# A change to a kernel

A Trainium2 kernel in raw Bass. Each change is traced through the code before it is run; then its result is given, and at the end why.

## The inputs

The reference program's inputs, by name, type and shape:

~~~text
L0_attn_x: float32 [4, 1024, 128]
L0_attn_Wq: float32 [128, 1024]
L0_attn_bq: float32 [1024]
L0_attn_Wk: float32 [128, 1024]
L0_attn_bk: float32 [1024]
L0_attn_Wv: float32 [128, 1024]
L0_attn_bv: float32 [1024]
L0_attn_Wo: float32 [1024, 128]
L0_attn_bo: float32 [128]
L0_ffn_gate_w: float32 [8, 128]
L0_ffn_expert_bias: float32 [8]
L0_ffn_w_up: float32 [8, 512, 128]
L0_ffn_w_down: float32 [8, 128, 512]
~~~

## The kernel

This version passes the check below. Parts that the changes do not touch are left out, as marked.

~~~python
from contextlib import ExitStack
import numpy as np
import concourse.bass as bass
from concourse import mybir
P = 128
B, T, D = 4, 1024, 128
NTOK = B * T
NTILE = NTOK // P
TPB = 4
BLK = TPB * P
NBLK = NTOK // BLK
E, I, TOPK = 8, 512, 2
# ... lines 13 to 41 left out
W_UP, W_DOWN, W_QKV, W_OUT = range(4)
# ... lines 43 to 74 left out
def build(nc, d):
    with ExitStack() as ctx:
# ... lines 77 to 82 left out
        xnh = xsrc[:, 0:NTOK].rearrange("p (t d) -> p t d", d=D)
# ... lines 84 to 101 left out
        gate_sb = sb("gate_sb", [P, E])
# ... lines 103 to 109 left out
        ident = sb("ident", [P, P])
# ... lines 111 to 120 left out
        s_y = sb("s_y", [P, 1])
# ... lines 122 to 132 left out
        gcol = sb("gcol", [P, 6, NTILE])
# ... lines 134 to 136 left out
        w12 = sb("w12", [P, 2, NTILE])
# ... lines 138 to 174 left out
        arena_a = sb("arena_a", [P, 4096])
        arena_b = sb("arena_b", [P, 4096])
        arena_c = sb("arena_c", [P, 7520])
        def carve(arena):
            at = [0]
            def take(n, dt=F32):
# ... lines 181 to 183 left out
                assert at[0] <= arena.shape[1], at[0]
# ... lines 185 to 190 left out
        first_xT32 = [take(BLK) for _ in range(NBLK)]
# ... lines 192 to 195 left out
        take = carve(arena_b)
# ... lines 197 to 200 left out
        take = carve(arena_b)
# ... lines 202 to 205 left out
        yl = [arena[:, i * 2 * BLK:(i + 1) * 2 * BLK].rearrange("p (t c d) -> p t c d", c=2, d=D)
              for arena in (arena_a, arena_c) for i in range(4)]
        TAIL = ((0, 1), (1, 3), (3, 5), (5, 7), (7, 8))
        take = carve(arena_a)
        q_trig = [take(BLK) for _ in range(2)]
        q_hi, q_lo = take(2 * BLK, F16), take(2 * BLK, F16)
        k_trig = take(TPB * 2 * P)
        bias_rows = take(2 * HD, F16).rearrange("p (j f) -> p j f", j=2)
        take = carve(arena_b)
        q_relu = [take(BLK) for _ in range(2)]
        k_relu = take(BLK)
        probs = take(2 * BLK)
        probs_hi, probs_lo = take(2 * BLK, F16), take(2 * BLK, F16)
        take = carve(arena_c)
        k_hi, k_lo = take(TPB * 2 * P, F16), take(TPB * 2 * P, F16)
        v_hi, v_lo = (take(TPB * 2 * VZ, F16).rearrange("p (c h f) -> p (c h) f", c=TPB, h=2) for _ in range(2))
        o32 = take(BLK).rearrange("p (c h f) -> p c h f", c=TPB, h=2)
        oT = take(2 * BLK, F16)
        s_pref = take((TPB - 1) * 2 * VZ)
        s_hi, s_lo = take(TPB * 2 * VZ, F16), take(TPB * 2 * VZ, F16)
        s_run = take((UPB + 1) * NHP * 2 * VZ).rearrange("p (u n f) -> p u n f", u=UPB + 1, n=NHP)
# ... lines 227 to 233 stand in the diff
        ps_y = [bank[2][:, 1, 0:2 * D], bank[3][:, 0, 0:2 * D]]
        ps_tr = bank[3][:, 1, :]
        ps_so = bank[0]
        ps_st = bank[1]
        ps_pj = [bank[2][:, 0, :], bank[2][:, 1, :]]
        ps_op = bank[3][:, 0, :]
        in_x = [sem("in_x0"), sem("in_x1")]
        in_up, in_dn, in_att = sem("in_up"), sem("in_dn"), sem("in_att")
        in_const, in_tab = sem("in_const"), sem("in_tab")
        out_done = sem("out_done")
        zeroed = sem("zeroed")
        bias_zeroed = sem("bias_zeroed")
        const_ready = sem("const_ready")
        first_stats, first_mean, first_var, first_rstd, first_norm, first_tr, first_hi = (
            sem(f"first_{n}") for n in "stats mean var rstd norm tr hi".split())
        max_part, max_all = sem("max_part"), sem("max_all")
        scale_step = sem("scale_step")
        scale_ready = sem("scale_ready")
# ... lines 252 to 254 left out
        ln_read, ln_mean, ln_step, ln_rstd, ln_norm = (sem(f"ln_{n}") for n in "read mean step rstd norm".split())
        ln_tr, ln_hi, ln_lo = (sem(n) for n in ("ln_tr", "ln_hi", "ln_lo"))
        gate_mm, gate_read = sem("gate_mm"), sem("gate_read")
        gate_step, gate_exp, gate_in = sem("gate_step"), sem("gate_exp"), sem("gate_in")
# ... lines 259 to 294 left out
        HALF = NTILE // 2
        TPI = 8
        def first_ln_stats(v, half):
            v.wait_ge(in_x[half], 16)
            for t in range(half * HALF, (half + 1) * HALF):
# ... lines 300 to 302 left out
            for t in range(half * HALF, (half + 1) * HALF):
# ... lines 304 to 306 left out
            tiles = slice(half * HALF, (half + 1) * HALF)
            nc.vector.tensor_scalar(first_var4[:, tiles], first_mv[:, tiles, 1], LN_EPS, 4.0, ALU.add, ALU.mult
                                    ).then_inc(first_var, 1)
        def first_ln_power(g, half):
            g.wait_ge(first_var, half + 1)
            tiles = slice(half * HALF, (half + 1) * HALF)
            nc.gpsimd.tensor_tensor(first_rstdh[:, tiles], first_var4[:, tiles], minus_half[:, tiles], ALU.pow
                                    ).then_inc(first_rstd, 1)
        def first_sum(g, half):
            g.wait_ge(first_norm, (NBLK // 2) * (half + 1))
            tiles = slice(half * HALF, (half + 1) * HALF)
            nc.gpsimd.tensor_tensor(x_tok[:, tiles, :], x_tok[:, tiles, :], xnh[:, tiles, :], ALU.add
                                    ).then_inc(f["x_sum"], 1)
        def first_ln_apply(v, half):
            v.wait_ge(first_rstd, half + 1)
            with v.Fori(half * HALF // TPI, (half + 1) * HALF // TPI) as i:
                for t in range(TPI):
                    tile = bass.ds(i * TPI + t, 1)
                    op = nc.vector.tensor_scalar(
                        xnh[:, tile, :].rearrange("p a d -> p (a d)"), x_tok[:, tile, :].rearrange("p a d -> p (a d)"),
                        first_mv[:, tile, 0:1].rearrange("p a s -> p (a s)"), first_rstdh[:, tile],
                        ALU.subtract, ALU.mult)
                    if t % TPB == TPB - 1:
# ... lines 330 to 352 stand in the diff
            nc.vector.scalar_tensor_tensor(
                logits[:, bass.ds(n * TPB, TPB), :], ps[:, 0:TPB * E].rearrange("p (t e) -> p t e", t=TPB), scale,
                gbias[:].unsqueeze(1).to_broadcast([P, TPB, E]), ALU.mult, ALU.add).then_inc(gate_read, 1)
        EARLY = NBLK // 2
        LN_ORDER = [(0, n) for n in range(EARLY)]
        for n in range(EARLY):
            LN_ORDER += [(1, n), (0, EARLY + n)]
        LN_ORDER += [(1, n) for n in range(EARLY, NBLK)]
        def turn(r, n):
            return LN_ORDER.index((r, n))
        def ln_stats(v, r, n):
            for t in range(TPB):
                i = nc.vector.bn_stats(st6[:, t, :], tile_of(x_tok, n, t))
            i.then_inc(ln_read, 1)
            v.wait_ge(ln_read, turn(r, n) + 1)
            at_least(v, ln_rstd, turn(r, n))
# ... lines 369 to 403 left out
        def ln_transpose(pe, r, n):
            pe.wait_ge(ln_norm, turn(r, n) + 1)
            for t in range(TPB):
                i = nc.tensor.transpose(ps_tr[:, t * P:(t + 1) * P], xn_new[:, t, :], ident[:])
            i.then_inc(ln_tr, 1)
        def ln_copy(act, r, n):
            if turn(r, n):
                r_was, n_was = LN_ORDER[turn(r, n) - 1]
                if r_was:
                    act.wait_ge(gate_mm, NBLK + n_was + 1)
# ... lines 414 to 444 left out
        def gate_product(pe, n):
            pe.wait_ge(ln_hi, turn(1, n) + 2)
            for t in range(TPB):
                i = nc.tensor.matmul(ps_tr[:, t * E:(t + 1) * E], xT32[:, t * P:(t + 1) * P], gate_sb[:],
                                     start=True, stop=True)
            i.then_inc(gate_mm, 1)
        def gate_logits(v, r, n):
            v.wait_ge(gate_mm, r * NBLK + n + 1)
            read_logits(v, n, ps_tr)
        GATE_BEFORE = (0, 1, 3, 5, 7, 9, 11, 13, 15, 17)
        GATE_STEPS = 19
        GATE_PIECES = 10
        GATE_AFTER = (EARLY, NBLK, NBLK + 4, NBLK + 6, NBLK + 8)
        def gate_tiles(i):
            if i < 2:
                return slice(i * HALF, (i + 1) * HALF), HALF
            at, count, _ = GROUPS[i - 2]
            return slice(at, at + count), count
        def mask_of(i):
            return rt_mask[:].rearrange("p e t -> p (e t)")[:, 0:E * gate_tiles(i)[1]]
        def gating(v, i, j):
# ... lines 466 to 472 stand in the diff
                v.wait_ge(gate_step, step[0])
            def col(c):
                return gcol[:, c, tiles]
            def wide(c):
                return col(c).unsqueeze(2).to_broadcast([P, T, E])
            if j == 0:
                v.wait_ge(gate_read, GATE_AFTER[i])
                then(nc.vector.tensor_reduce(col(0), lg, AX_X, ALU.max))
                nc.vector.tensor_tensor(gt_, lg, wide(0), ALU.subtract).then_inc(gate_in, 1)
            elif j == 1:
                v.wait_ge(gate_exp, i + 1)
                then(nc.vector.tensor_reduce(col(0), gw_, AX_X, ALU.add))
                then(nc.vector.reciprocal(col(1), col(0)))
            elif j == 2:
                then(nc.vector.tensor_tensor(gw_, gw_, wide(1), ALU.mult))
                then(nc.vector.tensor_reduce(col(2), gw_, AX_X, ALU.max))
            elif j == 3:
                then(nc.vector.tensor_tensor(gt_, gw_, wide(2), ALU.is_equal))
                then(nc.vector.tensor_tensor(gt_, gt_, ranks, ALU.mult))
            elif j == 4:
                then(nc.vector.tensor_reduce(col(3), gt_, AX_X, ALU.max))
                then(nc.vector.tensor_tensor(gs, gt_, wide(3), ALU.is_equal))
            elif j == 5:
                then(nc.vector.scalar_tensor_tensor(gt_, gs, -2.0, gw_, ALU.mult, ALU.add))
                then(nc.vector.tensor_reduce(col(4), gt_, AX_X, ALU.max))
            elif j == 6:
                then(nc.vector.tensor_tensor(gt_, gt_, wide(4), ALU.is_equal))
                then(nc.vector.tensor_tensor(gt_, gt_, ranks, ALU.mult))
            elif j == 7:
                then(nc.vector.tensor_reduce(col(3), gt_, AX_X, ALU.max))
                then(nc.vector.tensor_tensor(gt_, gt_, wide(3), ALU.is_equal))
            elif j == 8:
# ... lines 505 to 523 stand in the diff
            nc.scalar.activation(gw[:, tiles, :], gt[:, tiles, :], ACT.Exp).then_inc(gate_exp, 1)
        def route_product(pe, i):
            pe.wait_ge(mask_ready, i + 1)
            if i:
                pe.wait_ge(route_read, i)
            mask, n = mask_of(i), E * gate_tiles(i)[1]
            nc.tensor.matmul(ps_tr[:, 0:n], below_b[:], mask, start=True, stop=True)
            nc.tensor.matmul(ps_tr[:, n:2 * n], ones_b[:], mask, start=True, stop=True).then_inc(route_mm, 1)
        ROUTE_STEPS = 16
        def route(v, i):
            half = i % 2
            tiles = slice(half * HALF, (half + 1) * HALF)
            step = [ROUTE_STEPS * i]
            def then(ins):
                ins.then_inc(route_step, 1)
                step[0] += 1
                v.wait_ge(route_step, step[0])
            def flat(t3):
                return t3[:].rearrange("p e t -> p (e t)")
            v.wait_ge(route_mm, i + 1)
            then(nc.vector.tensor_copy(flat(rt_tot), ps_tr[:, P:2 * P]))
            then(nc.vector.tensor_tensor_scan(flat(rt_incl), flat(keep), flat(rt_tot), 0.0, ALU.mult, ALU.add))
            nc.vector.tensor_scalar(rt_int[:], rt_incl[:, :, HALF - 1], float(2 * P - 1), None, ALU.add)
            nc.vector.tensor_tensor(flat(rt_base), flat(rt_incl), ps_tr[:, 0:P], ALU.add).then_inc(route_read, 1)
            v.wait_ge(route_read, i + 1)
            nc.vector.tensor_tensor(flat(rt_base), flat(rt_base), flat(rt_tot), ALU.subtract)
            then(nc.vector.tensor_scalar(rt_int[:], rt_int[:], 0x0FFFFF00, None, ALU.bitwise_and))
            then(nc.vector.tensor_copy(rt_pad[:], rt_int[:]))
            then(nc.vector.tensor_tensor_scan(rt_end[:], ones8[:], rt_pad[:], 0.0, ALU.mult, ALU.add))
            then(nc.vector.tensor_tensor(rt_pad[:], rt_end[:], rt_pad[:], ALU.subtract))
            then(nc.vector.tensor_tensor(rt_base[:], rt_base[:], rt_pad[:].unsqueeze(2).to_broadcast([P, E, HALF]),
                                         ALU.add))
            for choice, picked in enumerate((gsel, gt)):
                then(nc.vector.tensor_tensor(rt_prod[:], picked[:, tiles, :], rt_base[:].rearrange("p e t -> p t e"),
                                             ALU.mult))
                then(nc.vector.tensor_reduce(rt_slot[:, choice, :], rt_prod[:], AX_X, ALU.add))
            then(nc.vector.tensor_copy(slot_idx[:, half, :, :], rt_slot[:]))
            reached = arena_wide
            then(nc.vector.tensor_tensor(reached, slot_tile[:].unsqueeze(2).to_broadcast([P, NTABLE, E]),
                                         rt_end[:].unsqueeze(1).to_broadcast([P, NTABLE, E]), ALU.is_ge))
            then(nc.vector.tensor_reduce(rt_tile[:], reached, AX_X, ALU.add))
            then(nc.vector.scalar_tensor_tensor(rt_tile[:], rt_tile[:], float(E - 1), digit[:], ALU.min, ALU.mult))
            then(nc.vector.tensor_reduce(rt_pack[:], rt_tile[:].rearrange("p (g u) -> p g u", u=8), AX_X, ALU.add))
            nc.vector.tensor_copy(tile_e[:, half, :], rt_pack[:]).then_inc(route_done, 1)
            assert step[0] == ROUTE_STEPS * (i + 1), step[0]
        SLOT_STEPS = (0, 9, 31, 52)
        def route_next(v, g):
            tiles, T = gate_tiles(g + 2)
            n = E * T
            step = [SLOT_STEPS[g]]
            def then(ins):
                ins.then_inc(slot_step, 1)
                step[0] += 1
                v.wait_ge(slot_step, step[0])
# ... lines 578 to 587 left out
            then(nc.vector.tensor_tensor_scan(flat(rt_incl), flat(keep) if T == HALF else keep8, flat(rt_tot), 0.0,
# ... lines 589 to 595 left out
            for choice, picked in enumerate((gsel, gt)):
                then(nc.vector.tensor_tensor(rt_prod[:, 0:T, :], picked[:, tiles, :],
                                             by_e(rt_base).rearrange("p e t -> p t e"), ALU.mult))
                then(nc.vector.tensor_reduce(rt_slot[:, choice, 0:T], rt_prod[:, 0:T, :], AX_X, ALU.add))
            nc.vector.tensor_copy(slot_idx2[:, :, tiles], rt_slot[:, :, 0:T]).then_inc(slots_done, 1)
# ... lines 601 to 636 left out
            assert step[0] == SLOT_STEPS[g + 1], (g, step[0])
# ... lines 638 to 649 left out
        for group, steps, more in ((0, [(5, hp) for hp in range(2, 8)] + [(6, hp) for hp in range(8)],
# ... lines 651 to 653 left out
            for step in steps:
                behind = 2 if step in more else 1
                SCATTER[step] = group, range(part, part + 1), range(part + 1, part + 1 + behind)
                part += 1 + behind
            assert part == 2 * GROUPS[group][1]
        def stored(g, slot):
            return 16 * len([x for x in range(g) if x % 3 == slot])
        def split_high(act, i):
            half = i % 2
            act.wait_ge(first_norm, (NBLK // 2) * (half + 1))
            nc.scalar.activation(xhl[:, half, :, 0:D], xnh[:, half * HALF:(half + 1) * HALF, :], ACT.Copy, scale=XSCALE
                                 ).then_inc(xhl_hi, 1)
        def split_low(v, i):
            half = i % 2
            v.wait_ge(xhl_hi, i + 1)
            nc.vector.scalar_tensor_tensor(xhl[:, half, :, D:2 * D], xnh[:, half * HALF:(half + 1) * HALF, :], XSCALE,
                                           xhl[:, half, :, 0:D], ALU.mult, ALU.subtract).then_inc(xhl_lo, 1)
        def scatter(g, i, tiles):
            half, k = i % 2, i // 2
            if tiles[0] == 0:
                g.wait_ge(xhl_lo, i + 1)
                g.wait_ge(route_done, i + 1)
                if k == 0:
                    g.wait_ge(xs_zero[half], 16)
            for t in tiles:
                for choice in range(2):
                    nc.gpsimd.indirect_dma_start(
                        d["xs"][half], bass.IndirectOffsetOnAxis(slot_idx[:, half, choice, t:t + 1], axis=0),
                        xhl[:, half, t, :], None).then_inc(scat[half], 16)
        def rows_of(q):
            if EARLY <= q < NBLK:
# ... lines 685 to 724 left out
        def combine_first(v, q, tile0):
# ... lines 726 to 728 left out
            for t in range(TPB):
                i = nc.vector.tensor_scalar(zt[:, t, :], rows_of(q)[:, t, 0, :], w12[:, 0, tile0 + t:tile0 + t + 1], None,
                                            ALU.mult)
            i.then_inc(f["comb_mul"], 1)
        def combine_second(v, q, tile0):
            v.wait_ge(f["comb_mul"], q + 1)
            for t in range(TPB):
                i = nc.vector.scalar_tensor_tensor(zt[:, t, :], rows_of(q)[:, t, 1, :], w12[:, 1, tile0 + t:tile0 + t + 1],
# ... lines 737 to 748 left out
        def finish_apply(v, q):
            tiles = slice((q % 8) * TPB, (q % 8 + 1) * TPB)
            if q < EARLY:
# ... lines 752 to 758 left out
            nc.vector.tensor_tensor(x_tok[:, tiles, :], x_tok[:, tiles, :], zt[:], ALU.add).then_inc(f["fin_x"], 1)
# ... lines 760 to 766 left out
        def ffn_pe(pe, k):
# ... lines 768 to 787 left out
                    nc.tensor.matmul(dst, w_hi, x_hi, start=True, stop=False)
                    nc.tensor.matmul(dst, w_hi, x_lo, start=False, stop=False)
                    i = nc.tensor.matmul(dst, w_lo, x_hi, start=False, stop=True)
                i.then_inc(f["up_done"], 1)
            def down(G, at_e):
                pe.wait_ge(f["lo_done"], G + 1)
                if G > 1:
                    pe.wait_ge(f["y_used"], G - 1)
                for c in range(CH):
                    w_hi, w_lo = (w[:, bass.ds(at_e + c * D, D)] for w in (flat_dn_hi, flat_dn_lo))
                    for s in range(2):
                        dst = ps_y[G % 2][:, s * D:(s + 1) * D]
                        cols = slice((2 * c + s) * P, (2 * c + s + 1) * P)
                        hi, lo = h_hi[G % 4][:, cols], h_lo[G % 4][:, cols]
                        nc.tensor.matmul(dst, hi, w_hi, start=(c + s == 0), stop=False, skip_group_check=True)
                        nc.tensor.matmul(dst, lo, w_hi, start=False, stop=False, skip_group_check=True)
# ... lines 804 to 810 stand in the diff
                pe.wait_ge(route_read, 3)
            was = ()
            for i in (2 * k, 2 * k + 1):
                pe.wait_ge(route_done, i + 1)
                packs = [pe.value_load(tile_e[0:1, i % 2, g:g + 1], min_val=0, max_val=2 ** 24 - 1) for g in range(3)]
                if not was:
                    turn_in(NPAIR * i)
                    turn_in(NPAIR * i + 1)
                for p in range(turns(k, i)):
                    G = NPAIR * i + p
                    if p < NPAIR:
                        up(G, expert_at(packs, p))
                    if 2 <= p < NPAIR + 2:
                        down(G - 2, expert_at(packs, p - 2))
                    elif was and p < 2:
                        down(G - 2, expert_at(was, NPAIR + p - 2))
# ... lines 827 to 832 left out
                    if k and i % 2 == 0:
# ... lines 834 to 837 left out
                        if p == 6:
                            pe.wait_ge(gate_read, 2 * NBLK)
                            route_product(pe, 3)
                if runs_on(k, i):
                    was = packs
        def ffn_act(act, k):
            for i in (2 * k, 2 * k + 1):
                for p in range(PAIRS_AND_MORE if i % 2 else NPAIR):
# ... lines 846 to 857 left out
                    if k and i % 2 == 0:
                        if p == 2:
                            ln_copy(act, 1, NBLK - 1)
                        if p == 4:
                            gating_exp(act, 3)
        def ffn_dve(v, k):
# ... lines 864 to 872 left out
            def take_y(G):
                v.wait_ge(f["down_done"], G + 1)
                if G > 2:
                    v.wait_ge(out_ys[G % 3], 16 * (G // 3))
                nc.vector.tensor_copy(y_sb[G % 3].rearrange("p s f -> p (s f)"), ps_y[G % 2]).then_inc(f["y_used"], 1)
            for i in (2 * k, 2 * k + 1):
                joined = i % 2 and runs_on(k, i - 1)
                if not joined:
                    copy_in(NPAIR * i)
                    copy_in(NPAIR * i + 1)
                for p in range(turns(k, i)):
                    G, q = NPAIR * i + p, 4 * (i - 1)
                    if 2 <= p < NPAIR + 2 or (joined and p < 2):
                        take_y(G - 2)
                    if p < NPAIR - 2 or (runs_on(k, i) and p < NPAIR):
# ... lines 888 to 893 stand in the diff
                            ln_stats(v, 1, NBLK - 1)
                        if p == 1:
                            ln_apply(v, 1, NBLK - 1)
                        if p == 3:
                            ln_split(v, NBLK - 1)
                            gate_logits(v, 1, NBLK - 1)
                            gating(v, 3, 0)
                        if p == 5:
                            for j in range(1, GATE_PIECES):
                                gating(v, 3, j)
                        if p == 6:
                            route(v, 3)
                    if i % 2 and spread(p, 9):
                        b = (p - 9) // 4
                        finish_apply(v, q + b)
# ... lines 909 to 911 left out
                    if i % 2 and spread(p, 6):
                        combine(v, q + (p - 6) // 4)
                    if i % 2 and k == 0 and spread(p, 12):
                        ln_apply(v, 0, (p - 12) // 4)
                    if i % 2 and k == 0 and spread(p, 15):
                        ln_low(v, (p - 15) // 4)
            if k:
                for q in range(NBLK + EARLY, 2 * NBLK):
                    combine(v, q)
                    finish_apply(v, q)
        def ffn_pool(g, k):
            def finishing(q, power, norm):
                gather(g, q)
                if power is not None:
                    finish_power(g, power)
# ... lines 927 to 935 stand in the diff
            else:
                ln_power(g, 1, NBLK - 1)
                add_input(g, NBLK - 1)
                scatter(g, 3, range(0, HALF))
            q = 8 * k
            finishing(q, None, None)
            finishing(q + 1, q, None)
            finishing(q + 2, q + 1, q)
            finishing(q + 3, q + 2, q + 1)
            for b in (2, 3):
                if b == 3:
                    finish_power(g, q + 3)
                if k == 0:
                    ln_power(g, 0, b)
            if k:
# ... lines 951 to 955 left out
        def ffn_sync(sp, k):
            def load(G):
                i, p = divmod(G, NPAIR)
                if p == 0:
                    sp.wait_ge(scat[i % 2], 16 * 2 * HALF * (k + 1))
# ... lines 961 to 986 left out
            if k:
                rows = d["out"].rearrange("(t p) d -> p t d", p=P)
                for n in range(NBLK):
                    sp.wait_ge(f["fin_x"], 8 + n + 1)
                    tiles = slice(n * TPB, (n + 1) * TPB)
                    sp.dma_start(rows[:, tiles, :], x_tok[:, tiles, :]).then_inc(out_done, 16)
        HALVES_DONE = 2 * NPAIR
        def second_pe(pe):
# ... lines 995 to 1041 left out
            for p in range(SECOND + 2):
# ... lines 1043 to 1054 left out
                if p == 5:
                    pe.wait_ge(gate_read, 2 * NBLK)
                    route_product(pe, 4)
        def second_act(act):
# ... lines 1059 to 1062 left out
            for p in range(SECOND):
# ... lines 1064 to 1072 left out
                if p == 3:
                    twin(act, NBLK - 1)
                    gating_exp(act, 4)
# ... lines 1076 to 1079 left out
            for group, (b0, b1) in enumerate(TAIL):
# ... lines 1081 to 1087 left out
        def second_dve(v):
# ... lines 1089 to 1114 left out
            for p in range(SECOND + 2):
# ... lines 1116 to 1121 left out
                if p == 2:
                    ln_split(v, NBLK - 1)
                    gate_logits(v, 1, NBLK - 1)
                    gating(v, 4, 0)
                if p == 4:
                    for j in range(1, GATE_PIECES):
                        gating(v, 4, j)
# ... lines 1129 to 1138 left out
            for group, (b0, b1) in enumerate(TAIL):
# ... lines 1140 to 1150 left out
                tiles = slice(b0 * TPB, b1 * TPB)
                v.wait_ge(last_ag, b1)
                nc.vector.tensor_scalar(neg_mean[:, tiles], first_mv[:, tiles, 0], -1.0, None, ALU.mult)
                nc.vector.tensor_scalar(first_var4[:, tiles], first_mv[:, tiles, 1], LN_EPS, 4.0, ALU.add, ALU.mult
                                        ).then_inc(last_var, 1)
        def second_pool(g):
# ... lines 1157 to 1162 left out
            def power(group):
                b0, b1 = TAIL[group]
                tiles = slice(b0 * TPB, b1 * TPB)
                g.wait_ge(last_var, group + 1)
                nc.gpsimd.tensor_tensor(first_rstdh[:, tiles], first_var4[:, tiles], minus_half[:, tiles], ALU.pow
                                        ).then_inc(last_pow, 1)
                g.wait_ge(last_pow, group + 1)
                nc.gpsimd.tensor_tensor(last_shift[:, tiles], first_rstdh[:, tiles], neg_mean[:, tiles], ALU.mult
# ... lines 1171 to 1189 left out
        def second_sync(sp):
# ... lines 1191 to 1216 left out
            for b in range(NBLK):
                sp.wait_ge(last_x, b + 1)
                tiles = slice(b * TPB, (b + 1) * TPB)
                sp.dma_start(out[:, tiles, :], x_tok[:, tiles, :]).then_inc(out_done, 16)
# ... lines 1221 to 1229 left out
        def three(dst, lhs, rhs, first, last):
            nc.tensor.matmul(dst, lhs[0], rhs[0], start=first, stop=False, skip_group_check=True)
            nc.tensor.matmul(dst, lhs[0], rhs[1], start=False, stop=False, skip_group_check=True)
            return nc.tensor.matmul(dst, lhs[1], rhs[0], start=False, stop=last, skip_group_check=True)
# ... lines 1234 to 1264 left out
        def attention_pe(pe):
# ... lines 1266 to 1271 left out
            def transpose_out(s):
                pe.wait_ge(a["o32_done"], s + 2)
                for c in range(TPB):
                    i = nc.tensor.transpose(ps_tr[:, c * P:(c + 1) * P],
                                            o32[:, c, :, :].rearrange("p h f -> p (h f)"), ident[:])
# ... lines 1277 to 1284 left out
            def step_body(n, hp):
# ... lines 1286 to 1310 left out
                if hp:
                    if hp == 5 and n:
                        pe.wait_ge(ln_hi, turn(1, n - 1) + 2)
                    if hp == 2 and 1 < n <= EARLY + 1:
                        pe.wait_ge(ln_hi, turn(0, EARLY + n - 2) + 2)
                    if hp == 6:
                        pe.wait_ge(gate_read, NBLK + n)
# ... lines 1318 to 1362 left out
                if n == 5 and hp == 0:
                    route_product(pe, 2)
                if n == 7 and hp == 0:
                    route_product(pe, 3)
# ... lines 1367 to 1372 left out
                if hp == 1 and 1 < n <= EARLY + 1:
                    ln_transpose(pe, 0, EARLY + n - 2)
# ... lines 1375 to 1381 left out
        def attention_act(act):
# ... lines 1383 to 1402 left out
            def q_high(s):
                high(q_hi, arena_a[:, 0:2 * BLK], a["q_trig_done"], s + 1, a["q_hi_done"])
# ... lines 1405 to 1421 left out
            for b in range(B):
                for u in range(UPB):
                    n = b * UPB + u
                    for hp in range(NHP):
# ... lines 1426 to 1447 left out
                        if hp == 5:
                            if 0 < n <= EARLY:
                                finish_line(act, EARLY + n - 1)
                        if n == 4 and hp == 6:
                            gating_exp(act, 2)
                        if n == 6 and hp == 6:
                            gating_exp(act, 3)
# ... lines 1455 to 1457 left out
                        if hp == 0 and 1 < n <= EARLY + 1:
                            ln_line(act, 0, EARLY + n - 2)
                        if hp == 1 and 1 < n <= EARLY + 1:
                            ln_copy(act, 0, EARLY + n - 2)
# ... lines 1462 to 1465 left out
        def attention_dve(v):
# ... lines 1467 to 1526 left out
            def beside(n, hp):
# ... lines 1528 to 1531 left out
                if 0 < n <= EARLY:
                    late = EARLY + n - 1
# ... lines 1534 to 1540 left out
                if 1 < n <= EARLY + 1 and hp == 3:
                    ln_low(v, EARLY + n - 2)
                for i, first in ((2, 4), (3, 6)):
                    at = NHP * (n - first) + hp - 6
                    if 0 <= at < 3:
                        for j in ((0,), (1, 2, 3, 4), (5, 6, 7, 8, 9))[at]:
                            gating(v, i, j)
# ... lines 1548 to 1574 left out
        def attention_pool(g):
# ... lines 1576 to 1588 left out
            for b in range(B):
                for u in range(UPB):
                    n = b * UPB + u
                    for hp in range(NHP):
                        s = NHP * n + hp
                        g.wait_ge(a["q_hi_done"], s + 1)
                        nc.gpsimd.tensor_tensor(q_lo, arena_a[:, 0:2 * BLK], q_hi, ALU.subtract
# ... lines 1596 to 1612 left out
                        if n < EARLY:
                            gather(g, EARLY + n, (hp,))
                        if 0 < n <= EARLY and hp == 4:
                            finish_power(g, EARLY + n - 1)
                        if 0 < n <= EARLY and hp == 7:
                            ln_power(g, 0, EARLY + n - 1)
                        scatter_next(g, group, behind)
        TINY = float(2.0 ** -99)
        def largest_of(v, col, src, last=False):
            i = nc.vector.tensor_reduce(largest[:, col:col + 1], src, AX_X, ALU.max, apply_absolute_value=True)
            if last:
                i.then_inc(max_part, 1)
        def reduce_largest(g, c0, c1, k):
            g.wait_ge(max_part, k + 1)
            nc.gpsimd.partition_all_reduce(largest_all[:, c0:c1], largest[:, c0:c1], P, RMAX).then_inc(max_all, 1)
# ... lines 1628 to 1632 left out
        def power_of_two(v, col, src):
            at = slice(col, col + 1)
# ... lines 1635 to 1638 left out
            link(v, nc.vector.tensor_scalar(s_w[:, at], rpow2[:, at], QKV_SCALE if col == W_QKV else 2.0 ** 14, None,
                                            ALU.mult))
        flat_dn_hi, flat_dn_lo = (w[:].rearrange("p c d -> p (c d)") for w in (wdn_hi, wdn_lo))
        def scale_up(v):
            v.wait_ge(max_all, 1)
            power_of_two(v, W_UP, largest_all[:, 0:1])
            link(v, nc.vector.tensor_scalar(s_pre[:], pow2[:, W_UP:W_UP + 1], 2.0 ** -25, None, ALU.mult))
            nc.vector.tensor_scalar(s_h[:], rpow2[:, W_UP:W_UP + 1], 2.0 ** 7, None, ALU.mult).then_inc(scale_ready, 1)
        def scale_down(v):
            v.wait_ge(max_all, 2)
            power_of_two(v, W_DOWN, largest_all[:, 1:2])
            link(v, nc.vector.tensor_scalar(s_tmp[:, 1:2], pow2[:, W_DOWN:W_DOWN + 1], 2.0 ** -21, None, ALU.mult))
            nc.vector.tensor_tensor(s_y[:], s_tmp[:, 1:2], pow2[:, W_UP:W_UP + 1], ALU.mult).then_inc(scale_ready, 1)
        def expert_weights_high(act, k):
            hi, raw, col = ((wup_hi[:], arena_a[:], W_UP), (flat_dn_hi, arena_b[:], W_DOWN))[k]
            act.wait_ge(scale_ready, k + 1)
            nc.scalar.activation(hi, raw, ACT.Copy, scale=s_w[:, col:col + 1]).then_inc(split_hi, 1)
        def expert_weights_low(v, col):
            hi, lo, raw, ready = ((wup_hi[:], wup_lo[:], arena_a[:], w_up_ready),
# ... lines 1658 to 1665 stand in the diff
            raw = [arena_a[:, i * HD:(i + 1) * HD] for i in range(4)]
            s_qkvw, s_outw = s_w[:, W_QKV:W_QKV + 1], s_w[:, W_OUT:W_OUT + 1]
            def both(hi, lo, src, scale):
                link(v, nc.vector.tensor_scalar(hi, src, scale, None, ALU.mult))
                return nc.vector.scalar_tensor_tensor(lo, src, scale, hi, ALU.mult, ALU.subtract)
            if j < 4:
                if j == 0:
                    v.wait_ge(in_att, 16 * 4)
                    v.wait_ge(in_tab, 16 * TABLES)
                    for col, bias in enumerate((bv_row, bk_row, bq_sb), 5):
                        largest_of(v, col, bias[:])
                largest_of(v, (2, 3, 4, 8)[j], raw[j], last=(j == 3))
            elif j == 4:
                v.wait_ge(max_all, 3)
                link(v, nc.vector.tensor_reduce(s_tmp[:, 1:2], largest_all[:, 2:8], AX_X, ALU.max))
                power_of_two(v, W_QKV, s_tmp[:, 1:2])
# ... lines 1682 to 1697 left out
            else:
                link(v, nc.vector.tensor_tensor(part_row[:, 0:1], s_qkvw, ident[:, 1:2], ALU.mult))
                link(v, nc.vector.tensor_tensor(part_row[:, 1:2], ident[:, 0:1], ident[:, 1:2], ALU.subtract))
# ... lines 1701 to 1711 left out
            assert chain[0] == LINKS + LINKS_BEFORE[j + 1], (j, chain[0])
        small = ((ident[:], d["c_ident"]), (gate_sb[:], d["gate_w"]), (route_raw, d["c_route"]), (rank[:], d["c_rank"]),
# ... lines 1714 to 1723 left out
        def _(sp):
            x = d["x"].rearrange("(t p) d -> p t d", p=P)
            for half in range(2):
                tiles = slice(half * HALF, (half + 1) * HALF)
                sp.dma_start(x_tok[:, tiles, :], x[:, tiles, :]).then_inc(in_x[half], 16)
            sp.dma_start(arena_a[:], d["w_up"]).then_inc(in_up, 16)
            sp.dma_start(arena_b[:], d["w_down"]).then_inc(in_dn, 16)
            sp.wait_ge(zeroed, 2)
            clear(sp, 0)
            for dst, src in tables:
                sp.dma_start(dst, src).then_inc(in_tab, 16)
            clear(sp, 1)
            sp.wait_ge(w_up_ready, 1)
            for j, name in enumerate(("wq", "wk", "wv", "wo")):
                sp.dma_start(arena_a[:, j * HD:(j + 1) * HD], d[name]).then_inc(in_att, 16)
            ffn_sync(sp, 0)
            clear_next(sp)
            second_sync(sp)
            sp.wait_ge(out_done, 16 * NBLK)
        @block.scalar
        def _(act):
# ... lines 1745 to 1754 stand in the diff
            ffn_act(act, 0)
            attention_act(act)
            second_act(act)
        @block.gpsimd
        def _(g):
            give(g, a["s_lo_done"])
            nc.gpsimd.memset(minus_half[:], -0.5)
            nc.gpsimd.memset(bias_one[:], 0.0).then_inc(bias_zeroed, 1)
            g.wait_ge(bias_zeroed, 1)
            nc.gpsimd.memset(bias_one[0:2, :], BIAS_ONE)
            nc.gpsimd.memset(ones_b[:], 1.0)
            nc.gpsimd.memset(ones8[:], 1.0).then_inc(zeroed, 1)
            nc.gpsimd.memset(zeros, 0.0).then_inc(zeroed, 1)
# ... lines 1768 to 1775 stand in the diff
        @block.vector
        def _(v):
            give(v, ln_lo, a["s_ready"], a["o32_done"], a["att_sum"])
            first_ln_stats(v, 0)
# ... lines 1780 to 1790 stand in the diff
            nc.vector.tensor_scalar(minus_i[:], ident[:], -1.0 / FEATURE, None, ALU.mult)
            at = NTABLE
            nc.vector.tensor_copy(slot_tile[:], route_raw[:, 0:at])
            nc.vector.tensor_copy(keep[:].rearrange("p e t -> p (e t)"), route_raw[:, at:at + E * NTILE // 2])
# ... lines 1795 to 1811 stand in the diff
            nc.vector.memset(blank[:, D:D + 1], float(2 ** 20)).then_inc(blank_step, 1)
            ffn_dve(v, 0)
            attention_dve(v)
            second_dve(v)
        @block.tensor
# ... lines 1817 to 1822 stand in the diff
            second_pe(pe)
_ORDER = ("x", "wq", "wk", "wv", "wo", "bq2", "bkT", "bk", "bv", "bo", "gate_w", "gbias", "w_up", "w_down")
def kernel(L0_attn_x, L0_attn_Wq, L0_attn_bq, L0_attn_Wk, L0_attn_bk, L0_attn_Wv, L0_attn_bv, L0_attn_Wo, L0_attn_bo,
           L0_ffn_gate_w, L0_ffn_expert_bias, L0_ffn_w_up, L0_ffn_w_down):
    import concourse.bacc as bacc
    from concourse.bass_utils import run_bass_kernel_spmd
    bq = np.asarray(L0_attn_bq).reshape(H, DH).T
    arrays = {
        "x": np.asarray(L0_attn_x).reshape(NTOK, D),
        "wq": L0_attn_Wq, "wk": L0_attn_Wk, "wv": L0_attn_Wv,
        "wo": np.asarray(L0_attn_Wo).reshape(NHP, P, D).transpose(1, 0, 2).reshape(P, NHP * D),
        "bq2": np.concatenate([bq, bq], 0),
        "bkT": np.asarray(L0_attn_bk).reshape(NHP, P).T,
        "bk": L0_attn_bk, "bv": L0_attn_bv, "bo": L0_attn_bo,
        "gate_w": np.asarray(L0_ffn_gate_w).T,
        "gbias": L0_ffn_expert_bias,
# ... lines 1839 to 1855 left out
~~~

## The check

Each version is built for the chip and then run in the instruction-level simulator with its race detector on. The run must end, and the outputs must be finite and agree with the reference within bounds. A version can fail by a data race, a semaphore race, a deadlock, NaN or inf, wrong values, a read of memory that it has not written, or a refusal by the build. The simulator fills memory that was never written with NaN and refuses most reads of bytes that still belong to an earlier tile.

## Change 1, to the kernel above

~~~diff
--- before.py
+++ after.py
@@ -227,7 +227,7 @@
         den = take(2 * TPB).rearrange("p (h c) -> p h c", h=2)
         rden = take(2 * TPB).rearrange("p (h c) -> p h c", h=2)
         bank = [ctx.enter_context(nc.psum_tensor(f"bank{i}", [P, 2, BLK], F32)) for i in range(4)]
-        ps_first = [bank[n // 2][:, n % 2, :] for n in range(NBLK)]
+        ps_first = [bank[n // 2][:, n % 2, :] for n in range(NBLK - 1)] + [bank[0][:, 0, :]]
         ps_pre = [bank[0], bank[1]]
         h32 = [ps[:, :, :].rearrange("p c t -> p (c t)") for ps in ps_pre]
         ps_x = bank[2][:, 0, 0:2 * P].bitcast(F16)
@@ -330,23 +330,26 @@
                         op.then_inc(first_norm, 1)
         def first_transpose(pe):
             pe.wait_ge(in_const, 16 * len(small))
-            for n in range(NBLK):
-                pe.wait_ge(first_norm, n + 1)
-                for t in range(TPB):
-                    i = nc.tensor.transpose(ps_first[n][:, t * P:(t + 1) * P], xnh[:, n * TPB + t, :], ident[:])
-                i.then_inc(first_tr, 1)
-            for n in range(NBLK):
-                pe.wait_ge(first_hi, n + 1)
-                for t in range(TPB):
-                    i = nc.tensor.matmul(ps_first[n][:, t * E:(t + 1) * E], first_xT32[n][:, t * P:(t + 1) * P],
-                                         gate_sb[:], start=True, stop=True)
-                i.then_inc(gate_mm, 1)
-        def first_copy(act):
-            for n in range(NBLK):
+            for blocks in (range(EARLY), range(EARLY, NBLK)):
+                for n in blocks:
+                    pe.wait_ge(first_norm, n + 1)
+                    if n == NBLK - 1:
+                        pe.wait_ge(gate_read, 1)
+                    for t in range(TPB):
+                        i = nc.tensor.transpose(ps_first[n][:, t * P:(t + 1) * P], xnh[:, n * TPB + t, :], ident[:])
+                    i.then_inc(first_tr, 1)
+                for n in blocks:
+                    pe.wait_ge(first_hi, n + 1)
+                    for t in range(TPB):
+                        i = nc.tensor.matmul(ps_first[n][:, t * E:(t + 1) * E], first_xT32[n][:, t * P:(t + 1) * P],
+                                             gate_sb[:], start=True, stop=True)
+                    i.then_inc(gate_mm, 1)
+        def first_copy(act, blocks):
+            for n in blocks:
                 act.wait_ge(first_tr, n + 1)
                 nc.scalar.activation(first_xT32[n], ps_first[n], ACT.Copy, scale=XSCALE).then_inc(first_hi, 1)
-        def first_logits(v):
-            for n in range(NBLK):
+        def first_logits(v, blocks):
+            for n in blocks:
                 v.wait_ge(gate_mm, n + 1)
                 read_logits(v, n, ps_first[n], 2.0 / XSCALE)
         def read_logits(v, n, ps, scale=2.0):
@@ -466,7 +469,7 @@
             tiles, T = gate_tiles(i)
             lg, gw_, gt_, gs = logits[:, tiles, :], gw[:, tiles, :], gt[:, tiles, :], gsel[:, tiles, :]
             ranks = rank[:].unsqueeze(1).to_broadcast([P, T, E])
-            step = [GATE_STEPS * i + GATE_BEFORE[j]]
+            step = [gate_base(i) + GATE_BEFORE[j]]
             def then(ins):
                 ins.then_inc(gate_step, 1)
                 step[0] += 1
@@ -505,19 +508,24 @@
                 then(nc.vector.scalar_tensor_tensor(col(5), col(2), GATE_EPS, col(4), ALU.add, ALU.add))
                 then(nc.vector.reciprocal(col(5), col(5)))
             else:
-                if i < 2:
-                    w_1, w_2 = w12[:, 0, tiles], w12[:, 1, tiles]
-                else:
+                if i > 1:
                     meta = source(GROUPS[i - 2][2], T, F32)
                     nc.vector.tensor_copy(meta[:, :, :, D], place[:, tiles, :])
                     w_1, w_2 = meta[:, :, 0, D + 1], meta[:, :, 1, D + 1]
-                then(nc.vector.scalar_tensor_tensor(w_1, col(2), s_y[:, 0:1], col(5), ALU.mult, ALU.mult))
-                then(nc.vector.scalar_tensor_tensor(w_2, col(4), s_y[:, 0:1], col(5), ALU.mult, ALU.mult))
+                    then(nc.vector.scalar_tensor_tensor(w_1, col(2), s_y[:, 0:1], col(5), ALU.mult, ALU.mult))
+                    then(nc.vector.scalar_tensor_tensor(w_2, col(4), s_y[:, 0:1], col(5), ALU.mult, ALU.mult))
                 if i:
                     v.wait_ge(route_mm, i)
                 nc.vector.tensor_tensor(mask_of(i).rearrange("p (e t) -> p t e", e=E), gs, gt_, ALU.add
                                         ).then_inc(mask_ready, 1)
-            assert step[0] == GATE_STEPS * i + (GATE_BEFORE + (GATE_STEPS,))[j + 1], (j, step[0])
+            assert step[0] == gate_base(i) + (GATE_BEFORE + (GATE_STEPS if i > 1 else 17,))[j + 1], (j, step[0])
+        def gate_base(i):
+            return GATE_STEPS * i if i > 1 else 17 * i
+        def choice_weights(v):
+            for c, column in enumerate((2, 4)):
+                nc.vector.scalar_tensor_tensor(w12[:, c, :], gcol[:, column, :], s_y[:, 0:1], gcol[:, 5, :],
+                                               ALU.mult, ALU.mult).then_inc(gate_step, 2)
+                v.wait_ge(gate_step, 34 + 2 * (c + 1))
         def gating_exp(act, i):
             tiles = gate_tiles(i)[0]
             act.wait_ge(gate_in, i + 1)
@@ -804,7 +812,6 @@
                         i = nc.tensor.matmul(dst, hi, w_lo, start=False, stop=(c + s == CH), skip_group_check=True)
                 i.then_inc(f["down_done"], 1)
             if k == 0:
-                route_product(pe, 0)
                 route_product(pe, 1)
                 pe.wait_ge(w_dn_ready, 1)
             else:
@@ -888,6 +895,8 @@
                         copy_in(G + 2)
                     if p < NPAIR:
                         low(G)
+                    if i == 0 and p in ATT_SETUP:
+                        attention_weights(v, ATT_SETUP[p])
                     if k and i % 2 == 0:
                         if p == 0:
                             v.wait_ge(a["att_x"], NBLK)
@@ -927,9 +936,13 @@
                 if k == 0 and norm is not None:
                     ln_power(g, 0, norm % 8)
             if k == 0:
-                scatter(g, 0, range(0, 10))
+                scatter(g, 0, range(0, 1))
+                reduce_largest(g, 0, 1, 0)
+                scatter(g, 0, range(1, 4))
+                reduce_largest(g, 1, 2, 1)
+                scatter(g, 0, range(4, 14))
                 reduce_largest(g, 2, 9, 2)
-                scatter(g, 0, range(10, HALF))
+                scatter(g, 0, range(14, HALF))
                 scatter(g, 1, range(0, HALF))
                 first_sum(g, 0)
                 first_sum(g, 1)
@@ -1658,8 +1671,8 @@
                                   (flat_dn_hi, flat_dn_lo, arena_b[:], w_dn_ready))[col]
             v.wait_ge(split_hi, col + 1)
             nc.vector.scalar_tensor_tensor(lo, raw, s_w[:, col:col + 1], hi, ALU.mult, ALU.subtract).then_inc(ready, 1)
-        ATT_SETUP_SLOTS = ((0, 0), (0, 2), (0, 4), (0, 6), (0, 10), (0, 12), (0, 14),
-                           (1, 0), (1, 6), (1, 8), (1, 10), (1, 12))
+        ATT_PIECES = 12
+        ATT_SETUP = {1: 7, 4: 8, 7: 9, 10: 10, 13: 11}
         LINKS, LINKS_BEFORE = 10, (0, 0, 0, 0, 0, 16, 17, 18, 19, 20, 22, 28, 33)
         def attention_weights(v, j):
             chain[0] = LINKS + LINKS_BEFORE[j]
@@ -1745,10 +1758,11 @@
             for dst, src in small:
                 act.dma_start(dst, src).then_inc(in_const, 16)
             give(act, ln_hi)
-            first_copy(act)
+            first_copy(act, range(EARLY))
             split_high(act, 0)
+            first_copy(act, range(EARLY, NBLK))
+            gating_exp(act, 0)
             split_high(act, 1)
-            gating_exp(act, 0)
             expert_weights_high(act, W_UP)
             gating_exp(act, 1)
             expert_weights_high(act, W_DOWN)
@@ -1768,8 +1782,6 @@
             g.wait_ge(zeroed, 2)
             first_ln_power(g, 0)
             first_ln_power(g, 1)
-            reduce_largest(g, 0, 1, 0)
-            reduce_largest(g, 1, 2, 1)
             ffn_pool(g, 0)
             attention_pool(g)
             second_pool(g)
@@ -1780,11 +1792,6 @@
             first_ln_stats(v, 1)
             first_ln_apply(v, 0)
             first_ln_apply(v, 1)
-            v.wait_ge(in_up, 16)
-            largest_of(v, 0, arena_a[:], last=True)
-            scale_up(v)
-            v.wait_ge(in_dn, 16)
-            largest_of(v, 1, arena_b[:], last=True)
             v.wait_ge(in_const, 16 * len(small))
             v.wait_ge(zeroed, 2)
             nc.vector.tensor_copy(ident_h[:], ident[:])
@@ -1795,17 +1802,29 @@
             nc.vector.tensor_copy(below_b[:], route_raw[:, at + E * NTILE // 2:at + E * NTILE // 2 + P])
             nc.vector.tensor_copy(digit[:], route_raw[:, at + E * NTILE // 2 + P:]).then_inc(const_ready, 1)
             v.wait_ge(const_ready, 1)
-            first_logits(v)
+            first_logits(v, range(EARLY))
+            for j in range(GATE_PIECES):
+                gating(v, 0, j)
+            split_low(v, 0)
+            route(v, 0)
+            v.wait_ge(in_up, 16)
+            largest_of(v, 0, arena_a[:], last=True)
+            first_logits(v, range(EARLY, NBLK))
+            split_low(v, 1)
+            scale_up(v)
+            v.wait_ge(in_dn, 16)
+            largest_of(v, 1, arena_b[:], last=True)
+            for j in range(GATE_PIECES):
+                gating(v, 1, j)
             scale_down(v)
-            for i in range(2):
-                split_low(v, i)
-                for j in range(GATE_PIECES):
-                    gating(v, i, j)
-                route(v, i)
-                expert_weights_low(v, (W_UP, W_DOWN)[i])
+            choice_weights(v)
+            route(v, 1)
+            expert_weights_low(v, W_UP)
+            expert_weights_low(v, W_DOWN)
             assert chain[0] == LINKS
-            for j in range(len(ATT_SETUP_SLOTS)):
-                attention_weights(v, j)
+            for j in range(ATT_PIECES):
+                if j not in ATT_SETUP.values():
+                    attention_weights(v, j)
             nc.vector.tensor_copy(slot_next[:], region)
             nc.vector.memset(blank[:], 0.0).then_inc(blank_step, 1)
             v.wait_ge(blank_step, 1)
@@ -1817,6 +1836,7 @@
         def _(pe):
             first_transpose(pe)
             pe.wait_ge(const_ready, 1)
+            route_product(pe, 0)
             pe.wait_ge(gate_read, NBLK)
             ffn_pe(pe, 0)
             attention_pe(pe)
~~~

### Trace

1. Hunks in order.
- `ps_first[7]` moves from `bank[3][:, 1, :]` (which is `ps_tr`) to `bank[0][:, 0, :]`, shared with `ps_first[0]`.
- `first_transpose` runs in two halves; new `pe.wait_ge(gate_read, 1)` at n = 7. `first_copy` and `first_logits` take `blocks`.
- `gating` counts `gate_step` from `gate_base(i)`.
- `gating` j = 9 drops the `w12` writes for i < 2; new `choice_weights` writes `w12`, +2 each.
- `ffn_pe` loses `route_product(pe, 0)`.
- `ffn_dve` calls `attention_weights` 7..11 at i = 0, p = 1, 4, 7, 10, 13.
- `ffn_pool` takes in the three `reduce_largest` calls between `scatter` pieces.
- `ATT_PIECES`, `ATT_SETUP` replace `ATT_SETUP_SLOTS`.
- Scalar block reordered.
- Pool block loses two `reduce_largest` calls.
- Vector block loses the early `largest_of`/`scale_up`.
- Vector block reordered around the two halves.
- Tensor block gains `route_product(pe, 0)` after `first_transpose`.

2. Constants: NTILE = 32, NBLK = 8, EARLY = 4, HALF = 16, TPI = 8. `first_norm` rises once per 4 tiles, reaching 4 after half 0 and 8 after half 1.

3. New program order at the start.
- PE: T0..T3 (transposes), G0..G3 (gate matmuls), T4..T6, wait `gate_read` ≥ 1, T7, G4..G7, wait `const_ready`, `route_product(0)`, wait `gate_read` ≥ 8, `route_product(1)`.
- ACT: copies 0..3, `split_high(0)`, copies 4..7, `gating_exp(0)`, `split_high(1)`, `expert_weights_high(W_UP)`, `gating_exp(1)`, `expert_weights_high(W_DOWN)`.
- DVE: both `first_ln_apply`, constants, logits 0..3, `gating(0, 0..9)`, `split_low(0)`, `route(0)`, max of `arena_a`, logits 4..7, and so on.
- Pool: two `first_ln_power`, `scatter` tile 0, `reduce_largest` k = 0, tiles 1..3, k = 1, tiles 4..13, k = 2.

4. Does the start deadlock? DVE logits 0 needs `gate_mm` ≥ 1, given by G0 after ACT copy 0; `gate_read` becomes 1, releasing T7. ACT copy 7 then runs and G4..G7 follow. `gating(0, 0)` needs `gate_read` ≥ GATE_AFTER[0] = 4, met by logits 0..3, and raises `gate_in` to 1. `gating_exp(0)` comes after copy 7, which does not depend on gating. `mask_ready` = 1 releases `route_product(0)`, `route_mm` = 1 releases `route(0)`, `route_done` = 1. No cycle up to here.

5. Pool against DVE. `scatter(0, range(0, 1))` waits `xhl_lo` ≥ 1 and `route_done` ≥ 1, both raised before DVE's `largest_of(v, 0, ...)`. `reduce_largest` k = 0 gives `max_all` = 1. DVE: logits 4..7, `split_low(1)` (needs `xhl_hi` 2, ACT's `split_high(1)` waits only on `first_norm` 8), `scale_up` gives `scale_ready` 1. ACT passes `expert_weights_high(W_UP)` and reaches `gating_exp(1)`, which DVE's `gating(1, 1)` waits for. `max_part` = 2 precedes `gating(1)`, so `max_all` = 2 is available for `scale_down`. `route(1)` needs `route_mm` 2: PE has `gate_read` 8, `mask_ready` 2, `route_read` 1. `max_part` 3 comes from `attention_weights` j = 3, still ahead of `ffn_dve`, and j = 4 waits `max_all` 3. The chain ends.

6. `bank[0][:, 0, :]` reused by T7. Earlier accessors: T0 writes, copy 0 reads, G0 writes columns 0..31, logits 0 reads. `gate_read` ≥ 1 follows logits 0, which follows `gate_mm` 1, which follows `first_hi` 1. Only logits 0 can make the first increment. Copy 7 waits `first_tr` 8; logits 7 waits `gate_mm` 8. The wait at n == NBLK − 1 orders the reuse.

7. `route_product(0)` writes `ps_tr[:, 0:128]` and `[128:256]` (n = 8·16). No `ps_first` entry aliases `ps_tr` now, so logits 4..7 read other banks (bank[2] halves, `bank[3][:, 0, :]`, `bank[0][:, 0, :]`). `route_product(1)` waits `route_read` ≥ 1, after both PSUM reads of `route(0)`. `mask_of(1)` is rewritten behind `v.wait_ge(route_mm, 1)`. Both hazards have their wait.

8. `gate_step` counts. i = 0 ends at 17, i = 1 starts at `gate_base(1)` = 17 and ends at 34. For j = 9, i < 2: step = base + 17, and the assert expects base + `(GATE_BEFORE + (17,))[10]` = base + 17. `choice_weights` gives 36 then 38, waits 36 and 38. `gate_base(2)` = 38 matches. Every increment is waited for at once, so each value has one source.

9. `choice_weights` operands. `gcol[:, 2/4/5, :]` over all 32 tiles were written by `gating` 0 and 1, each write followed by `then`. `s_y[:, 0:1]` is written by the last line of `scale_down`: `nc.vector.tensor_tensor(s_y[:], s_tmp[:, 1:2], pow2[...], ALU.mult).then_inc(scale_ready, 1)`. The new order is `scale_down(v)` then `choice_weights(v)`. The first instruction of `choice_weights` is `scalar_tensor_tensor(w12[:, 0, :], gcol[:, 2, :], s_y[:, 0:1], ...)`, and its only wait comes after it, on `gate_step`.

10. Does anything order that write and that read? No DVE wait on `scale_ready` stands between them; the printed waiter of `scale_ready` is `act.wait_ge(scale_ready, k + 1)`. No DVE instruction intervenes. The Trainium skill, "VectorE: DVE Perf Modes", states that the pipeline drain does not make a same-engine read-after-write safe: a [P, 1] value written by one DVE op and used as the next op's per-partition scalar was read stale in every trial when no semaphore separated them. This is that pattern. Before the change, `split_low` and nine `gating` pieces with their `then` waits lay between `scale_down` and the first read of `s_y`; the removed block took that separation with it. The read of `s_y` is unordered with its write on every schedule.

11. Other new DVE neighbours. `gating(0, 9)` reads `gs` and `gt_`, written under `then`. `route(0)` then `largest_of` on `arena_a`: separated by `wait_ge(in_up, 16)`; `reached = arena_wide` is defined in lines left out, so its overlap with the arenas is not judged. `route(1)` rewrites `rt_slot` and `rt_pack` after many `then` waits on the same engine. `slot_idx[:, 1]` is disjoint from half 0 read by Pool.

12. ACT copies 4..7 write `first_xT32[4..7]`, read by G4..G7 behind `first_hi` 5..8. Which arena holds them stands in lines left out.

13. `attention_weights` 7..11 inside `ffn_dve`. `chain[0]` is reset per j and 0..6 precede 7..11 in order. Pieces 7 to 9 read `arena_a` slices; whether the FFN phase writes those bytes, and whether NPAIR reaches p = 13, is decided in lines left out.

14. Pool removals. The two `reduce_largest` calls keep their `max_part` waits 1, 2, 3 in order, and `max_all` still counts 1, 2, 3. `partition_all_reduce` reads `largest` columns 0, 1 and 2..8, each after its `max_part` increment.

15. Weighing. Steps 4 and 5 show no cycle, steps 6 to 8 close the PSUM reuse and the counts, and the asserts hold at build. The fault of steps 9 and 10 is certain and is met in the start phase, ahead of the moved attention setup of step 13, which stays undecided. The forecast is a data race reported on `s_y`, between the write in `scale_down` and the scalar read in `choice_weights`.

Verdict before the run: it fails with a data race (chance of passing: 14 in 100).

### Result

The version failed with a data race.

~~~text
RaceCondition: Single-core race (core 0)
READ(s_y) without proper synchronization with prior op WRITE(s_y) which is DVE instruction #186, but this READ is only synchronized with DVE instructions through #185.
Prior Instruction I-5656 : DVE TensorTensor wait:S[scale_step]>=10 out=[dt.float32@s_y_set:[[1, 128], [1, 1]]] in=[dt.float32@s_tmp_set+1:[[2, 128], [1, 1]], dt.float32@pow2_set:[[4, 128], [1, 1]]] op=AluOpType.mult  update:S[scale_ready]++1
Current Instruction I-5657 : DVE TensorScalarPtr out=[dt.float32@w12_set:[[64, 128], [1, 32]]] in=[dt.float32@gcol_set+64:[[192, 128], [1, 32]], dt.float32@s_y_set:[[1, 128], [1, 1]], dt.float32@gcol_set+160:[[192, 128], [1, 32]]] op0=AluOpType.mult reverse0=False op1=AluOpType.mult reverse1=False apply_transpose=False is_tensor_scalar_addr=False is_scalar_tensor_tensor=True is_tensor_tensor_scan=False negate_second_output=False  update:S[gate_step]+=2
~~~

## Trying a fix

Steps 9 and 10 found it: DVE #186, I-5656, writes `s_y` and raises `scale_ready`; I-5657 in `choice_weights` reads it, synchronized only through #185. The read needs the second count of `scale_ready`: `scale_up` gives 1, `scale_down` gives 2. The second product follows the same wait.

~~~diff
--- before.py
+++ after.py
@@ -523,4 +523,5 @@
             return GATE_STEPS * i if i > 1 else 17 * i
         def choice_weights(v):
+            v.wait_ge(scale_ready, 2)
             for c, column in enumerate((2, 4)):
                 nc.vector.scalar_tensor_tensor(w12[:, c, :], gcol[:, column, :], s_y[:, 0:1], gcol[:, 5, :],
~~~

The wait stands before the first read of `s_y`, and its count comes from DVE instructions already issued, so it adds no cycle and leaves `gate_step` at 34, 36 and 38. The rest of the start phase was traced without a fault up to here. The remaining risk is the moved `attention_weights` 7 to 11 inside `ffn_dve`, whose arena slices and neighbours rest on left-out lines; a race there could have been hidden. Passing is the likelier outcome. Chance of passing: 78 in 100.

The patched version passed the check.

The run confirms that the wait closes the race on `s_y` and that no further fault stood behind it in the simulator; the patched version was not run on a chip. It cures the fault: the wait adds only the missing order between the write and its reader, and the change stays whole. The forecast's "traced without a fault" passes over steps 11 and 12, which left arena overlaps undecided. Its remark on `attention_weights` rests on left-out lines, as it says.

## Why change 1 failed

The deciding rule: a same-engine read-after-write on DVE needs an explicit drain, or a wait on the writer's completion or on that of a later compute instruction of its engine, directly or through another engine that has waited for it. The check enforces it, and step 10 gives its source in the Trainium skill; on a chip `w12[:, 0, :]` would likely come from a stale value (not run). In the passing kernel the first reader, in `gating` j = 9, sat behind 17 `then` waits, each on a DVE instruction later than the write.

The trace in hindsight. Steps 9 and 10 decided it: they set the last line of `scale_down` beside the first instruction of `choice_weights` and found no wait between them. Step 1 is false in one count: `ffn_pool` takes in two `reduce_largest` calls, not three, since `reduce_largest(g, 2, 9, 2)` already stood there. Step 14 likewise gives the two moved calls three waits; theirs are `max_part` 1 and 2, and 3 belongs to the call that was already in `ffn_pool`. Step 11 takes `wait_ge(in_up, 16)` as a separation between `route(0)` and `largest_of`, but that wait counts a DMA and orders no two DVE instructions. None of these slips touches the fault.

Steps 11, 12 and 13 left points to lines not printed: the overlap of `arena_wide`, the arena behind `first_xT32`, the arena reads of `attention_weights` 7..11 inside `ffn_dve`, and whether NPAIR reaches p = 13. The patched version keeps all of these unchanged and passes, so the checker finds no race, deadlock or wrong value in them; that settles nothing about the chip. Step 5's claim that the chain of waits ends also passed over unprinted lines of `power_of_two` and the wait on `xs_zero` in `scatter`, whose increment is not printed; the pass bears the claim out.

To carry over. When a reorder brings a DVE instruction closer to the DVE instruction that writes one of its operands, here a [P, 1] scalar, check that an explicit drain, or a wait which covers the writer's completion or a later DVE compute instruction's, still stands between them. List the waits that used to lie between the two, since moving the reader drops them.
